# Value and output projection of the graph-attention layer rebuilt as a seven-product block multiply over graph pairs, with a fixed TensorE order and re-budgeted buffers

A Trainium2 kernel in Tile, reviewed for correctness before it was run.

## The reference

~~~python
import numpy as np
import jax
import jax.numpy as jnp
def _softmax(x, axis=-1):
    return jax.nn.softmax(x, axis=axis)
def _gelu(x):
    return jax.nn.gelu(x, approximate=True)
def _silu(x):
    return jax.nn.silu(x)
def _sigmoid(x):
    return jax.nn.sigmoid(x)
def _layernorm(x, axis=-1, eps=1e-5):
    m = jnp.mean(x, axis=axis, keepdims=True)
    v = jnp.var(x, axis=axis, keepdims=True)
    return (x - m) / jnp.sqrt(v + eps)
def _scatter_add(tgt, idx, src, axis=0):
    return tgt.at[idx].add(src)
def _segment_sum(src, seg, n):
    return jax.ops.segment_sum(src, seg, n)
kernel_name = 'mk_adj_preln_d2_adj_256_6af9d3'
def setup_inputs(seed: int = 0):
    np.random.seed(seed)
    _w = jnp.asarray
    def _rec_inputs():
        import jax
        import jax.numpy as jnp
        _gk = jax.random.key(seed)
        x = -0.0002928 + 1 * jax.random.normal(jax.random.fold_in(_gk, 1), (128, 128, 256), jnp.float32)
        _a = jax.random.bernoulli(jax.random.fold_in(_gk, 2), 0.03125, (128, 128, 128))
        _a = jnp.logical_or(_a, jnp.swapaxes(_a, -1, -2))
        _a = jnp.logical_or(_a, jnp.eye(128, dtype=bool))
        _af = _a.astype(jnp.float32)
        _af = _af * jax.random.uniform(jax.random.fold_in(_gk, 3), (128, 128, 128), jnp.float32, 0.05, 1)
        adj = _af
        return x, adj
    x, adj = _rec_inputs()
    def _L0_gnn_setup():
        import jax, jax.numpy as jnp
        import numpy as np
        key = jax.random.key(seed)
        k1, k2, k3, k4 = jax.random.split(key, 4)
        B, N, F_in, F_out = (8, 2048, 256, 256)
        x = jax.random.normal(k1, (B, N, F_in), dtype=jnp.float32)
        adj = jax.random.uniform(k2, (B, N, N), dtype=jnp.float32)
        stdv = 1.0 / np.sqrt(F_out)
        weight = jax.random.uniform(k3, (F_in, F_out), dtype=jnp.float32, minval=-stdv, maxval=stdv)
        bias = jax.random.uniform(k4, (F_out,), dtype=jnp.float32, minval=-stdv, maxval=stdv)
        return {'x': x, 'adj': adj, 'weight': weight, 'bias': bias}
    _L0_gnn_all = _L0_gnn_setup()
    _L0_gnn_in = {k: v for k, v in _L0_gnn_all.items() if k in ('weight', 'bias', )}
    del _L0_gnn_all
    def _L1_gnn_setup():
        import jax, jax.numpy as jnp
        import numpy as np
        DIM = 256
        HEADS = 8
        BS = 8
        N = 1024
        NEG = -1000000000.0
        key = jax.random.key(seed)
        ks = jax.random.split(key, 8)
        feats = jax.random.normal(ks[0], (BS, N, DIM), dtype=jnp.float32)
        adj_mat = (jax.random.uniform(ks[1], (BS, N, N)) < 0.1).astype(jnp.float32)
        s = 1.0 / np.sqrt(DIM)
        fc_w = jax.random.normal(ks[2], (DIM, DIM * HEADS), dtype=jnp.float32) * s
        fc_b = jnp.zeros((DIM * HEADS,), dtype=jnp.float32)
        q_w = jax.random.normal(ks[3], (DIM, 1), dtype=jnp.float32) * s
        q_b = jnp.zeros((1,), dtype=jnp.float32)
        k_w = jax.random.normal(ks[4], (DIM, 1), dtype=jnp.float32) * s
        k_b = jnp.zeros((1,), dtype=jnp.float32)
        fp_w = jax.random.normal(ks[5], (DIM * HEADS, DIM), dtype=jnp.float32) * (1.0 / np.sqrt(DIM * HEADS))
        fp_b = jnp.zeros((DIM,), dtype=jnp.float32)
        return {'feats': feats, 'adj_mat': adj_mat, 'fc_w': fc_w, 'fc_b': fc_b, 'q_w': q_w, 'q_b': q_b, 'k_w': k_w, 'k_b': k_b, 'fp_w': fp_w, 'fp_b': fp_b}
    _L1_gnn_all = _L1_gnn_setup()
    _L1_gnn_in = {k: v for k, v in _L1_gnn_all.items() if k in ('fc_w', 'fc_b', 'q_w', 'q_b', 'k_w', 'k_b', 'fp_w', 'fp_b', )}
    del _L1_gnn_all
    return {
        "x": x,
        "adj": adj,
        "L0_gnn_weight": _L0_gnn_in["weight"],
        "L0_gnn_bias": _L0_gnn_in["bias"],
        "L1_gnn_fc_w": _L1_gnn_in["fc_w"],
        "L1_gnn_fc_b": _L1_gnn_in["fc_b"],
        "L1_gnn_q_w": _L1_gnn_in["q_w"],
        "L1_gnn_q_b": _L1_gnn_in["q_b"],
        "L1_gnn_k_w": _L1_gnn_in["k_w"],
        "L1_gnn_k_b": _L1_gnn_in["k_b"],
        "L1_gnn_fp_w": _L1_gnn_in["fp_w"],
        "L1_gnn_fp_b": _L1_gnn_in["fp_b"],
    }
def reference(x, adj, L0_gnn_weight, L0_gnn_bias, L1_gnn_fc_w, L1_gnn_fc_b, L1_gnn_q_w, L1_gnn_q_b, L1_gnn_k_w, L1_gnn_k_b, L1_gnn_fp_w, L1_gnn_fp_b):
    import jax
    import jax.numpy as jnp
    def _L0_gnn_ref(x, adj, weight, bias):
        import jax, jax.numpy as jnp
        import numpy as np
        support = jnp.einsum('bni,io->bno', x, weight)
        out = jnp.einsum('bnm,bmo->bno', adj, support)
        return out + bias
    def _L1_gnn_ref(feats, adj_mat, fc_w, fc_b, q_w, q_b, k_w, k_b, fp_w, fp_b):
        import jax, jax.numpy as jnp
        import numpy as np
        DIM = 256
        HEADS = 8
        BS = 8
        N = 1024
        NEG = -1000000000.0
        bs, n, dim = feats.shape
        feat_proj = (feats @ fc_w + fc_b).reshape(bs, n, HEADS, dim).transpose(0, 2, 1, 3)
        q = feat_proj @ q_w + q_b
        k = feat_proj @ k_w + k_b
        logits = q + jnp.swapaxes(k, -1, -2)
        masked = logits + (1.0 - adj_mat[:, None]) * NEG
        masked = jax.nn.leaky_relu(masked, negative_slope=0.01)
        attn = jax.nn.softmax(masked, axis=-1)
        out = attn @ feat_proj
        out = out.transpose(0, 2, 1, 3).reshape(bs, n, HEADS * dim)
        out = out @ fp_w + fp_b + feats
        return jax.nn.sigmoid(out)
    h = jnp.maximum(_layernorm(x, axis=-1), 0.0)
    x = x + _L0_gnn_ref(h, adj, L0_gnn_weight, L0_gnn_bias)
    h = jnp.maximum(_layernorm(x, axis=-1), 0.0)
    x = x + _L1_gnn_ref(h, adj, L1_gnn_fc_w, L1_gnn_fc_b, L1_gnn_q_w, L1_gnn_q_b, L1_gnn_k_w, L1_gnn_k_b, L1_gnn_fp_w, L1_gnn_fp_b)
    return x
_drawn_inputs = setup_inputs
def setup_inputs(seed=0):
    import zlib
    import numpy as np
    out = dict(_drawn_inputs(seed))
    spreads = {'L1_gnn_fc_b': (0.0, 0.661), 'L1_gnn_fp_b': (0.0, 0.646)}
    factors = {'L0_gnn_bias': 2.747}
    for name, (base, spread) in spreads.items():
        noise = np.random.default_rng([zlib.crc32(name.encode()), seed]).standard_normal(out[name].shape)
        drawn = base * np.exp(spread * noise) if base else spread * noise
        out[name] = jnp.asarray(drawn.astype(out[name].dtype))
    for name, factor in factors.items():
        out[name] = (out[name] * factor).astype(out[name].dtype)
    return out
~~~

## The kernel before

This version passed the check below.

~~~python
from contextlib import ExitStack
import concourse.bass as bass
import concourse.tile as tile
from concourse import mybir
from concourse.bass import ts
from concourse.masks import make_identity
from concourse._compat import with_exitstack
FP = mybir.dt.float32
AF = mybir.ActivationFunctionType
ALU = mybir.AluOpType
AX = mybir.AxisListType
PSUM = bass.MemoryType.PSUM
P = 128
D = 256
NC = D // P
H = 8
HD = H * D
GB = 4
Q = 32
NB = P // Q
NEG = -1000000000.0
EPS = 1e-5
@with_exitstack
def gnn_then_gat_kernel(
    ctx: ExitStack,
    tc: tile.TileContext,
    x: bass.AP,
    adj: bass.AP,
    w0: bass.AP,
    b0: bass.AP,
    fc_w: bass.AP,
    fc_b: bass.AP,
    q_w: bass.AP,
    q_b: bass.AP,
    k_w: bass.AP,
    k_b: bass.AP,
    fp_w: bass.AP,
    fp_b: bass.AP,
    out: bass.AP,
):
    nc = tc.nc
    NG = x.shape[0] // GB
    const = ctx.enter_context(tc.tile_pool(name="const", bufs=1))
    io = ctx.enter_context(tc.tile_pool(name="io", bufs=2))
    ident = const.tile([P, P], FP, name="ident")
    make_identity(nc, ident)
    eps = const.tile([P, 1], FP, name="eps")
    nc.vector.memset(eps, EPS)
    w0_sb = const.tile([P, NC, D], FP, name="w0_sb")
    nc.sync.dma_start(w0_sb, w0.rearrange("(c p) o -> p c o", p=P))
    b0_bc = const.tile([P, D], FP, name="b0_bc")
    nc.sync.dma_start(b0_bc, b0.partition_broadcast(P))
    fpb_bc = const.tile([P, D], FP, name="fpb_bc")
    nc.sync.dma_start(fpb_bc, fp_b.partition_broadcast(P))
    wm = const.tile([P, NC, HD], FP, name="wm")
    bm = const.tile([P, HD], FP, name="bm")
    wqk = const.tile([P, NC, Q], FP, name="wqk")
    nc.vector.memset(wqk, 0.0)
    mq = const.tile([P, 1], FP, name="mq")
    mk = const.tile([P, 1], FP, name="mk")
    lb = const.tile([P, 1], FP, name="lb")
    rb = const.tile([P, 1], FP, name="rb")
    heads = const.tile([P, H], FP, name="heads")
    def load(g):
        xg = io.tile([P, GB, D], FP, name="xg", tag="xg", bufs=3)
        nc.sync.dma_start(xg, x[ts(g, GB)].rearrange("b n d -> n b d"))
        ag = io.tile([P, GB, P], FP, name="ag", tag="ag", bufs=3)
        nc.sync.dma_start(ag, adj[ts(g, GB)].rearrange("b n m -> n b m"))
        return xg, ag
    with tc.tile_pool(name="setup", bufs=1) as sp, tc.tile_pool(
        name="setup_ps", bufs=2, space=PSUM
    ) as spp:
        NK = HD // P
        fcw = sp.tile([P, NC, HD], FP, name="fcw")
        nc.sync.dma_start(fcw, fc_w.rearrange("(c p) e -> p c e", p=P))
        fpq = sp.tile([P, NK, D + 2], FP, name="fpq")
        nc.sync.dma_start(fpq[:, :, 0:D], fp_w.rearrange("(k p) o -> p k o", p=P))
        qk_col = sp.tile([P, NC, 2], FP, name="qk_col")
        nc.sync.dma_start(qk_col[:, :, 0:1], q_w.rearrange("(c p) o -> p c o", p=P))
        nc.sync.dma_start(qk_col[:, :, 1:2], k_w.rearrange("(c p) o -> p c o", p=P))
        fcb = sp.tile([NK, P], FP, name="fcb")
        nc.sync.dma_start(fcb, fc_b.rearrange("(k p) -> k p", p=P))
        qkb = sp.tile([P, 2], FP, name="qkb")
        nc.sync.dma_start(qkb[:, 0:1], q_b.partition_broadcast(P))
        nc.sync.dma_start(qkb[:, 1:2], k_b.partition_broadcast(P))
        for k in range(NK):
            nc.gpsimd.tensor_copy(fpq[:, k, D : D + 2], qk_col[:, k % NC, :])
        fcwT = sp.tile([P, NK, D], FP, name="fcwT")
        for k2 in range(NK // 2):
            tp = spp.tile([P, 2, NC, P], FP, name="tp", tag="tp")
            for kk in range(2):
                for c in range(NC):
                    nc.tensor.transpose(tp[:, kk, c, :], fcw[:, c, ts(2 * k2 + kk, P)], ident)
            nc.vector.tensor_copy(
                fcwT[:, ts(k2, 2), :], tp.rearrange("p k c d -> p k (c d)")
            )
        for h in range(H):
            for c in range(NC):
                mp = spp.tile([P, D + 2], FP, name="mp", tag="mp")
                for kk in range(NC):
                    nc.tensor.matmul(
                        mp,
                        lhsT=fcwT[:, NC * h + kk, ts(c, P)],
                        rhs=fpq[:, NC * h + kk, :],
                        start=(kk == 0),
                        stop=(kk == NC - 1),
                    )
                nc.scalar.copy(wm[:, c, ts(h, D)], mp[:, 0:D])
                nc.vector.tensor_copy(wqk[:, c, h : h + 1], mp[:, D : D + 1])
                nc.vector.tensor_copy(wqk[:, c, H + h : H + h + 1], mp[:, D + 1 : D + 2])
        fcbT_ps = spp.tile([P, NK], FP, name="fcbT_ps", tag="tp")
        nc.tensor.transpose(fcbT_ps, fcb, ident[0:NK, 0:NK])
        fcbT = sp.tile([P, NK], FP, name="fcbT")
        nc.vector.tensor_copy(fcbT, fcbT_ps)
        fcb_bc = sp.tile([P, NK, P], FP, name="fcb_bc")
        nc.vector.tensor_copy(fcb_bc, fcbT.unsqueeze(2).to_broadcast([P, NK, P]))
        bqk = sp.tile([P, 2 * H], FP, name="bqk")
        for h in range(H):
            bp = spp.tile([P, D + 2], FP, name="bp", tag="mp")
            for kk in range(NC):
                nc.tensor.matmul(
                    bp,
                    lhsT=fcb_bc[:, NC * h + kk, :],
                    rhs=fpq[:, NC * h + kk, :],
                    start=(kk == 0),
                    stop=(kk == NC - 1),
                )
            nc.scalar.copy(bm[:, ts(h, D)], bp[:, 0:D])
            nc.vector.tensor_scalar(bqk[:, h : h + 1], bp[:, D : D + 1], qkb[:, 0:1], None, ALU.add)
            nc.vector.tensor_scalar(
                bqk[:, H + h : H + h + 1], bp[:, D + 1 : D + 2], qkb[:, 1:2], None, ALU.add
            )
        rows = sp.tile([P, Q], FP, name="rows")
        nc.vector.tensor_reduce(
            rows, ident.rearrange("p (g r) -> p r g", r=Q), AX.X, ALU.add
        )
        nc.vector.tensor_reduce(mq, rows[:, 0:H], AX.X, ALU.add)
        nc.vector.tensor_reduce(mk, rows[:, H : 2 * H], AX.X, ALU.add)
        nc.vector.tensor_tensor(heads, rows[:, 0:H], rows[:, H : 2 * H], ALU.add)
        sel = sp.tile([P, 2 * H], FP, name="sel")
        nc.vector.tensor_tensor(sel, rows[:, 0 : 2 * H], bqk, ALU.mult)
        bias = sp.tile([P, 1], FP, name="bias")
        nc.vector.tensor_reduce(bias, sel, AX.X, ALU.add)
        nc.vector.scalar_tensor_tensor(lb, bias, mq, mk, ALU.mult, ALU.add)
        nc.vector.scalar_tensor_tensor(rb, bias, mk, mq, ALU.mult, ALU.add)
    gp = ctx.enter_context(tc.tile_pool(name="group", bufs=2))
    at = ctx.enter_context(tc.tile_pool(name="attention", bufs=2))
    small = ctx.enter_context(tc.tile_pool(name="small", bufs=3))
    ps_l = ctx.enter_context(tc.tile_pool(name="ps_l", bufs=4, space=PSUM))
    ps_m = ctx.enter_context(tc.tile_pool(name="ps_m", bufs=3, space=PSUM))
    ps_o = ctx.enter_context(tc.tile_pool(name="ps_o", bufs=1, space=PSUM))
    def norm_relu(src, dst):
        st = small.tile([P, GB, 6], FP, name="st", tag="st")
        mv = small.tile([P, GB, 2], FP, name="mv", tag="mv")
        for b in range(GB):
            nc.vector.bn_stats(st[:, b, :], src[:, b, :])
            nc.vector.bn_aggr(mv[:, b, :], st[:, b, :])
        rstd = small.tile([P, GB], FP, name="rstd", tag="rstd")
        nc.scalar.activation(rstd, mv[:, :, 1], AF.Sqrt, bias=eps)
        nc.vector.reciprocal(rstd, rstd)
        for b in range(GB):
            nc.vector.tensor_scalar(
                dst[:, b, :], src[:, b, :], mv[:, b, 0:1], 0.0, ALU.subtract, ALU.max
            )
            nc.scalar.activation(
                dst[:, b, :], dst[:, b, :], AF.Copy, scale=rstd[:, b : b + 1]
            )
    def pre_a(g):
        s = {}
        s["xg"], s["ag"] = load(g)
        s["h"] = gp.tile([P, GB, D], FP, name="h", tag="h")
        norm_relu(s["xg"], s["h"])
        nc.gpsimd.tensor_tensor(
            s["xg"], s["xg"], b0_bc.unsqueeze(1).to_broadcast([P, GB, D]), ALU.add
        )
        tp = ps_m.tile([P, GB, P], FP, name="adj_ps", tag="m")
        for b in range(GB):
            nc.tensor.transpose(tp[:, b, :], s["ag"][:, b, :], ident)
        s["adjT"] = gp.tile([P, GB, P], FP, name="adjT", tag="adjT")
        nc.scalar.copy(s["adjT"], tp)
        s["mask"] = gp.tile([P, GB, P], FP, name="mask", tag="mask")
        nc.gpsimd.tensor_scalar(s["mask"], s["ag"], -1.0, -NEG, ALU.add, ALU.mult)
        return s
    def pre_b1(s):
        s["ahT"] = gp.tile([P, GB, NC, P], FP, name="ahT", tag="ahT")
        for b2 in range(GB // 2):
            pp = ps_m.tile([P, 2, NC, P], FP, name="ah_ps", tag="m")
            for bb in range(2):
                b = 2 * b2 + bb
                for c in range(NC):
                    nc.tensor.matmul(
                        pp[:, bb, c, :],
                        lhsT=s["h"][:, b, ts(c, P)],
                        rhs=s["adjT"][:, b, :],
                        start=True,
                        stop=True,
                    )
            nc.scalar.copy(s["ahT"][:, ts(b2, 2)], pp)
    def pre_b2(s):
        s["x1"] = gp.tile([P, GB, D], FP, name="x1", tag="x1")
        for b2 in range(GB // 2):
            op = ps_m.tile([P, 2, D], FP, name="x1_ps", tag="m")
            for bb in range(2):
                for c in range(NC):
                    nc.tensor.matmul(
                        op[:, bb, :],
                        lhsT=s["ahT"][:, 2 * b2 + bb, c, :],
                        rhs=w0_sb[:, c, :],
                        start=(c == 0),
                        stop=(c == NC - 1),
                    )
            nc.vector.tensor_tensor(
                s["x1"][:, ts(b2, 2), :], op, s["xg"][:, ts(b2, 2), :], ALU.add
            )
        s["h2"] = gp.tile([P, GB, D], FP, name="h2", tag="h2")
        norm_relu(s["x1"], s["h2"])
    def pre_c1(s):
        s["h2T"] = gp.tile([P, GB, NC, P], FP, name="h2T", tag="h2T")
        for b2 in range(GB // 2):
            tp = ps_m.tile([P, 2, NC, P], FP, name="h2T_ps", tag="m")
            for bb in range(2):
                for c in range(NC):
                    nc.tensor.transpose(
                        tp[:, bb, c, :], s["h2"][:, 2 * b2 + bb, ts(c, P)], ident
                    )
            nc.scalar.copy(s["h2T"][:, ts(b2, 2)], tp)
        nc.gpsimd.tensor_tensor(
            s["h2"], s["h2"], fpb_bc.unsqueeze(1).to_broadcast([P, GB, D]), ALU.add
        )
    def pre_c2(s):
        qk = ps_m.tile([P, P], FP, name="qk_ps", tag="m")
        for b in range(GB):
            for c in range(NC):
                nc.tensor.matmul(
                    qk[ts(b, Q), :],
                    lhsT=wqk[:, c, :],
                    rhs=s["h2T"][:, b, c, :],
                    start=(c == 0),
                    stop=(c == NC - 1),
                )
        s["left"] = gp.tile([P, P], FP, name="left", tag="left")
        nc.vector.tensor_scalar(s["left"], qk, mq, lb, ALU.mult, ALU.add)
        kr = small.tile([P, P], FP, name="kr", tag="kr")
        nc.vector.tensor_scalar(kr, qk, mk, rb, ALU.mult, ALU.add)
        s["right"] = gp.tile([P, NB, H, Q], FP, name="right", tag="right")
        nc.gpsimd.tensor_tensor(
            s["right"],
            heads.unsqueeze(1).unsqueeze(3).to_broadcast([P, NB, H, Q]),
            kr.rearrange("p (j c) -> p j c", c=Q).unsqueeze(2).to_broadcast([P, NB, H, Q]),
            ALU.mult,
        )
    def logits(s, half):
        if half == 0:
            s["a"] = [
                at.tile([P, NB, 2, H, Q], FP, name="attn", tag="attn", bufs=3)
                for _ in range(GB // 2)
            ]
        js = ts(half, NB // 2)
        lp = [ps_l.tile([P, NB // 2, H, Q], FP, name="logits", tag="l") for _ in range(GB)]
        for b in range(GB):
            nc.tensor.matmul(
                lp[b],
                lhsT=s["left"][ts(b, Q), :],
                rhs=s["right"][ts(b, Q), js],
                start=True,
                stop=True,
            )
        for b in range(GB):
            nc.vector.tensor_tensor(
                s["a"][b // 2][:, js, b % 2],
                lp[b],
                s["mask"][:, b, :]
                .rearrange("p (j c) -> p j c", c=Q)[:, js]
                .unsqueeze(2)
                .to_broadcast([P, NB // 2, H, Q]),
                ALU.add,
            )
    def softmax(s, b):
        a = s["a"][b // 2][:, :, b % 2]
        nc.vector.scalar_tensor_tensor(a, a, 0.01, a, ALU.mult, ALU.max)
        nmax = small.tile([P, H], FP, name="nmax", tag="nmax")
        nc.vector.tensor_reduce(
            nmax, a.rearrange("p j h c -> p h j c"), AX.XY, ALU.max, negate=True
        )
        total = small.tile([P, H], FP, name="total", tag="total")
        for h in range(H):
            nc.scalar.activation(
                a[:, :, h, :], a[:, :, h, :], AF.Exp,
                bias=nmax[:, h : h + 1], accum_out=total[:, h : h + 1],
            )
        nc.vector.reciprocal(total, total)
        nc.gpsimd.tensor_tensor(
            a, a, total.unsqueeze(1).unsqueeze(3).to_broadcast([P, NB, H, Q]), ALU.mult
        )
    def move(s, pair):
        ab = at.tile([P, NB, 2, H, Q], FP, name="attnB", tag="attnB", bufs=3)
        for i in range(NB):
            for j in range(NB):
                nc.sync.dma_start(ab[ts(j, Q), i], s["a"][pair][ts(i, Q), j])
        s["ab", pair] = ab
    def values(s, b, vt, blocks):
        for n in blocks:
            vp = ps_m.tile([P, 512], FP, name="v_ps", tag="m")
            for c in range(NC):
                nc.tensor.matmul(
                    vp,
                    lhsT=s["h2T"][:, b, c, :],
                    rhs=wm[:, c, ts(n, 512)],
                    start=(c == 0),
                    stop=(c == NC - 1),
                )
            nc.vector.tensor_tensor(vt[:, ts(n, 512)], vp, bm[:, ts(n, 512)], ALU.add)
    def attend(s, b, vt):
        aT = at.tile([P, H, P], FP, name="attnT", tag="attnT")
        nc.vector.transpose(
            aT.rearrange("p h (i r) -> p i h r", r=Q), s["ab", b // 2][:, :, b % 2]
        )
        op = ps_o.tile([P, D], FP, name="o_ps", tag="o")
        for h in range(H):
            nc.tensor.matmul(
                op, lhsT=aT[:, h, :], rhs=vt[:, ts(h, D)], start=(h == 0), stop=(h == H - 1)
            )
        nc.vector.tensor_tensor(s["z"][:, b, :], op, s["h2"][:, b, :], ALU.add)
    def finish(s, g):
        nc.scalar.activation(s["z"], s["z"], AF.Sigmoid)
        nc.gpsimd.tensor_tensor(s["z"], s["z"], s["x1"], ALU.add)
        nc.sync.dma_start(out[ts(g, GB)].rearrange("b n d -> n b d"), s["z"])
    cur = pre_a(0)
    pre_b1(cur)
    nxt = pre_a(1) if NG > 1 else None
    pre_b2(cur)
    pre_c1(cur)
    pre_c2(cur)
    logits(cur, 0)
    logits(cur, 1)
    for b in range(GB):
        softmax(cur, b)
        if b % 2:
            move(cur, b // 2)
    last = None
    for g in range(NG):
        after = None
        cur["z"] = gp.tile([P, GB, D], FP, name="z", tag="z")
        for b in range(GB):
            vt = at.tile([P, HD], FP, name="v", tag="v")
            if nxt is not None:
                if b == 0:
                    pre_b1(nxt)
                if b == 1:
                    pre_c1(nxt)
                if b == 2:
                    softmax(nxt, 0)
                if b == 3:
                    softmax(nxt, 2)
            values(cur, b, vt, range(0, 2))
            if nxt is not None:
                if b == 0:
                    pre_b2(nxt)
                if b == 1:
                    pre_c2(nxt)
                    logits(nxt, 0)
                if b == 2:
                    softmax(nxt, 1)
                    move(nxt, 0)
                if b == 3:
                    softmax(nxt, 3)
                    move(nxt, 1)
            if b == 1 and last is not None:
                finish(last, g - 1)
            if b == 3 and g + 2 < NG:
                after = pre_a(g + 2)
            values(cur, b, vt, range(2, 3))
            values(cur, b, vt, range(3, 4))
            if nxt is not None and b == 1:
                logits(nxt, 1)
            attend(cur, b, vt)
        last, cur, nxt = cur, nxt, after
    finish(last, NG - 1)
_INS = [
    "x", "adj", "L0_gnn_weight", "L0_gnn_bias", "L1_gnn_fc_w", "L1_gnn_fc_b", "L1_gnn_q_w",
    "L1_gnn_q_b", "L1_gnn_k_w", "L1_gnn_k_b", "L1_gnn_fp_w", "L1_gnn_fp_b",
]
_OUTS = [((128, 128, 256), "float32")]
def kernel(**inputs):
    import numpy as _np
    import concourse.bacc as _bacc
    import concourse.tile as _tile
    from concourse import mybir as _mybir
    from concourse.bass_utils import run_bass_kernel_spmd as _run
    nc = _bacc.Bacc("TRN2", target_bir_lowering=False, num_devices=1)
    arrays, args = {}, []
    for name in _INS:
        a = _np.ascontiguousarray(inputs[name])
        arrays[f"in_{name}_dram"] = a
        args.append(nc.dram_tensor(f"in_{name}_dram", a.shape, _mybir.dt.from_np(a.dtype), kind="ExternalInput").ap())
    for i, (shape, dtype) in enumerate(_OUTS):
        dt = _mybir.dt.from_np(_np.dtype(dtype))
        args.append(nc.dram_tensor(f"out_{i}_dram", shape, dt, kind="ExternalOutput").ap())
    with _tile.TileContext(nc) as tc:
        gnn_then_gat_kernel(tc, *args)
    r = _run(nc, [arrays], core_ids=[0])
    got = tuple(r.results[0][f"out_{i}_dram"] for i in range(len(_OUTS)))
    return got[0]
~~~

## The change

The change aggregates `h2` with the attention weights first and applies the folded weight `fc_w @ fp_w` afterwards. Two graphs by two feature halves then form a 2×2 block product, which the Winograd form of Strassen computes with seven multiplies instead of eight. The seven weight combinations are built once in setup, and `fc_b @ fp_w` is folded into `fpb_bc` because softmax rows sum to one. Work is cut into half-head units: each unit aggregates while the previous unit multiplies, the next group's preparation is placed as chores between steps, and the TensorE order is pinned to the written order.

~~~diff
--- before.py
+++ after.py
@@ -51,21 +51,20 @@
     b0_bc = const.tile([P, D], FP, name="b0_bc")
     nc.sync.dma_start(b0_bc, b0.partition_broadcast(P))
     fpb_bc = const.tile([P, D], FP, name="fpb_bc")
     nc.sync.dma_start(fpb_bc, fp_b.partition_broadcast(P))
-    wm = const.tile([P, NC, HD], FP, name="wm")
-    bm = const.tile([P, HD], FP, name="bm")
+    wt = [const.tile([P, H, P], FP, name=f"wt{m}") for m in range(7)]
     wqk = const.tile([P, NC, Q], FP, name="wqk")
     nc.vector.memset(wqk, 0.0)
     mq = const.tile([P, 1], FP, name="mq")
     mk = const.tile([P, 1], FP, name="mk")
     lb = const.tile([P, 1], FP, name="lb")
     rb = const.tile([P, 1], FP, name="rb")
     heads = const.tile([P, H], FP, name="heads")
     def load(g):
-        xg = io.tile([P, GB, D], FP, name="xg", tag="xg", bufs=3)
+        xg = io.tile([P, GB, D], FP, name="xg", tag="xg")
         nc.sync.dma_start(xg, x[ts(g, GB)].rearrange("b n d -> n b d"))
-        ag = io.tile([P, GB, P], FP, name="ag", tag="ag", bufs=3)
+        ag = io.tile([P, GB, P], FP, name="ag", tag="ag")
         nc.sync.dma_start(ag, adj[ts(g, GB)].rearrange("b n m -> n b m"))
         return xg, ag
     with tc.tile_pool(name="setup", bufs=1) as sp, tc.tile_pool(
         name="setup_ps", bufs=2, space=PSUM
@@ -85,8 +84,9 @@
         nc.sync.dma_start(qkb[:, 1:2], k_b.partition_broadcast(P))
         for k in range(NK):
             nc.gpsimd.tensor_copy(fpq[:, k, D : D + 2], qk_col[:, k % NC, :])
         fcwT = sp.tile([P, NK, D], FP, name="fcwT")
+        b12 = sp.tile([P, H, P], FP, name="b12")
         for k2 in range(NK // 2):
             tp = spp.tile([P, 2, NC, P], FP, name="tp", tag="tp")
             for kk in range(2):
                 for c in range(NC):
@@ -104,33 +104,45 @@
                         rhs=fpq[:, NC * h + kk, :],
                         start=(kk == 0),
                         stop=(kk == NC - 1),
                     )
-                nc.scalar.copy(wm[:, c, ts(h, D)], mp[:, 0:D])
+                nc.scalar.copy((wt[0], wt[1])[c][:, h, :], mp[:, 0:P])
+                nc.scalar.copy((b12, wt[2])[c][:, h, :], mp[:, P:D])
                 nc.vector.tensor_copy(wqk[:, c, h : h + 1], mp[:, D : D + 1])
                 nc.vector.tensor_copy(wqk[:, c, H + h : H + h + 1], mp[:, D + 1 : D + 2])
+        nc.vector.tensor_tensor(wt[4], b12, wt[0], ALU.subtract)
+        nc.vector.tensor_tensor(wt[6], wt[2], b12, ALU.subtract)
+        nc.vector.tensor_tensor(wt[5], wt[2], wt[4], ALU.subtract)
+        nc.vector.tensor_tensor(wt[3], wt[1], wt[5], ALU.subtract)
         fcbT_ps = spp.tile([P, NK], FP, name="fcbT_ps", tag="tp")
         nc.tensor.transpose(fcbT_ps, fcb, ident[0:NK, 0:NK])
         fcbT = sp.tile([P, NK], FP, name="fcbT")
         nc.vector.tensor_copy(fcbT, fcbT_ps)
         fcb_bc = sp.tile([P, NK, P], FP, name="fcb_bc")
         nc.vector.tensor_copy(fcb_bc, fcbT.unsqueeze(2).to_broadcast([P, NK, P]))
         bqk = sp.tile([P, 2 * H], FP, name="bqk")
+        bp = spp.tile([P, D], FP, name="bp", tag="mp")
+        for k in range(NK):
+            nc.tensor.matmul(
+                bp, lhsT=fcb_bc[:, k, :], rhs=fpq[:, k, 0:D], start=(k == 0), stop=(k == NK - 1)
+            )
+        nc.vector.tensor_tensor(fpb_bc, bp, fpb_bc, ALU.add)
+        qp = spp.tile([P, H, 2], FP, name="qp", tag="tp")
         for h in range(H):
-            bp = spp.tile([P, D + 2], FP, name="bp", tag="mp")
             for kk in range(NC):
                 nc.tensor.matmul(
-                    bp,
+                    qp[:, h, :],
                     lhsT=fcb_bc[:, NC * h + kk, :],
-                    rhs=fpq[:, NC * h + kk, :],
+                    rhs=qk_col[:, kk, :],
                     start=(kk == 0),
                     stop=(kk == NC - 1),
                 )
-            nc.scalar.copy(bm[:, ts(h, D)], bp[:, 0:D])
-            nc.vector.tensor_scalar(bqk[:, h : h + 1], bp[:, D : D + 1], qkb[:, 0:1], None, ALU.add)
-            nc.vector.tensor_scalar(
-                bqk[:, H + h : H + h + 1], bp[:, D + 1 : D + 2], qkb[:, 1:2], None, ALU.add
-            )
+        nc.vector.tensor_tensor(
+            bqk.rearrange("p (two h) -> p two h", two=2),
+            qp.rearrange("p h two -> p two h"),
+            qkb.unsqueeze(2).to_broadcast([P, 2, H]),
+            ALU.add,
+        )
         rows = sp.tile([P, Q], FP, name="rows")
         nc.vector.tensor_reduce(
             rows, ident.rearrange("p (g r) -> p r g", r=Q), AX.X, ALU.add
         )
@@ -145,10 +157,10 @@
         nc.vector.scalar_tensor_tensor(rb, bias, mk, mq, ALU.mult, ALU.add)
     gp = ctx.enter_context(tc.tile_pool(name="group", bufs=2))
     at = ctx.enter_context(tc.tile_pool(name="attention", bufs=2))
     small = ctx.enter_context(tc.tile_pool(name="small", bufs=3))
-    ps_l = ctx.enter_context(tc.tile_pool(name="ps_l", bufs=4, space=PSUM))
-    ps_m = ctx.enter_context(tc.tile_pool(name="ps_m", bufs=3, space=PSUM))
+    un = ctx.enter_context(tc.tile_pool(name="unit", bufs=2))
+    ps_m = ctx.enter_context(tc.tile_pool(name="ps_m", bufs=6, space=PSUM))
     ps_o = ctx.enter_context(tc.tile_pool(name="ps_o", bufs=1, space=PSUM))
     def norm_relu(src, dst):
         st = small.tile([P, GB, 6], FP, name="st", tag="st")
         mv = small.tile([P, GB, 2], FP, name="mv", tag="mv")
@@ -181,9 +193,9 @@
         s["mask"] = gp.tile([P, GB, P], FP, name="mask", tag="mask")
         nc.gpsimd.tensor_scalar(s["mask"], s["ag"], -1.0, -NEG, ALU.add, ALU.mult)
         return s
     def pre_b1(s):
-        s["ahT"] = gp.tile([P, GB, NC, P], FP, name="ahT", tag="ahT")
+        s["ahT"] = gp.tile([P, GB, NC, P], FP, name="ahT", tag="ahT", bufs=1)
         for b2 in range(GB // 2):
             pp = ps_m.tile([P, 2, NC, P], FP, name="ah_ps", tag="m")
             for bb in range(2):
                 b = 2 * b2 + bb
@@ -214,20 +226,17 @@
             )
         s["h2"] = gp.tile([P, GB, D], FP, name="h2", tag="h2")
         norm_relu(s["x1"], s["h2"])
     def pre_c1(s):
-        s["h2T"] = gp.tile([P, GB, NC, P], FP, name="h2T", tag="h2T")
+        s["h2T"] = gp.tile([P, GB, NC, P], FP, name="h2T", tag="h2T", bufs=1)
         for b2 in range(GB // 2):
             tp = ps_m.tile([P, 2, NC, P], FP, name="h2T_ps", tag="m")
             for bb in range(2):
                 for c in range(NC):
                     nc.tensor.transpose(
                         tp[:, bb, c, :], s["h2"][:, 2 * b2 + bb, ts(c, P)], ident
                     )
             nc.scalar.copy(s["h2T"][:, ts(b2, 2)], tp)
-        nc.gpsimd.tensor_tensor(
-            s["h2"], s["h2"], fpb_bc.unsqueeze(1).to_broadcast([P, GB, D]), ALU.add
-        )
     def pre_c2(s):
         qk = ps_m.tile([P, P], FP, name="qk_ps", tag="m")
         for b in range(GB):
             for c in range(NC):
@@ -241,9 +250,9 @@
         s["left"] = gp.tile([P, P], FP, name="left", tag="left")
         nc.vector.tensor_scalar(s["left"], qk, mq, lb, ALU.mult, ALU.add)
         kr = small.tile([P, P], FP, name="kr", tag="kr")
         nc.vector.tensor_scalar(kr, qk, mk, rb, ALU.mult, ALU.add)
-        s["right"] = gp.tile([P, NB, H, Q], FP, name="right", tag="right")
+        s["right"] = gp.tile([P, NB, H, Q], FP, name="right", tag="right", bufs=1)
         nc.gpsimd.tensor_tensor(
             s["right"],
             heads.unsqueeze(1).unsqueeze(3).to_broadcast([P, NB, H, Q]),
             kr.rearrange("p (j c) -> p j c", c=Q).unsqueeze(2).to_broadcast([P, NB, H, Q]),
@@ -255,9 +264,9 @@
                 at.tile([P, NB, 2, H, Q], FP, name="attn", tag="attn", bufs=3)
                 for _ in range(GB // 2)
             ]
         js = ts(half, NB // 2)
-        lp = [ps_l.tile([P, NB // 2, H, Q], FP, name="logits", tag="l") for _ in range(GB)]
+        lp = [ps_m.tile([P, NB // 2, H, Q], FP, name="logits", tag="m") for _ in range(GB)]
         for b in range(GB):
             nc.tensor.matmul(
                 lp[b],
                 lhsT=s["left"][ts(b, Q), :],
@@ -292,36 +301,100 @@
         nc.gpsimd.tensor_tensor(
             a, a, total.unsqueeze(1).unsqueeze(3).to_broadcast([P, NB, H, Q]), ALU.mult
         )
     def move(s, pair):
-        ab = at.tile([P, NB, 2, H, Q], FP, name="attnB", tag="attnB", bufs=3)
+        ab = at.tile([P, NB, 2, H, Q], FP, name="attnB", tag="attnB")
         for i in range(NB):
             for j in range(NB):
                 nc.sync.dma_start(ab[ts(j, Q), i], s["a"][pair][ts(i, Q), j])
         s["ab", pair] = ab
-    def values(s, b, vt, blocks):
-        for n in blocks:
-            vp = ps_m.tile([P, 512], FP, name="v_ps", tag="m")
-            for c in range(NC):
-                nc.tensor.matmul(
-                    vp,
-                    lhsT=s["h2T"][:, b, c, :],
-                    rhs=wm[:, c, ts(n, 512)],
-                    start=(c == 0),
-                    stop=(c == NC - 1),
-                )
-            nc.vector.tensor_tensor(vt[:, ts(n, 512)], vp, bm[:, ts(n, 512)], ALU.add)
-    def attend(s, b, vt):
-        aT = at.tile([P, H, P], FP, name="attnT", tag="attnT")
-        nc.vector.transpose(
-            aT.rearrange("p h (i r) -> p i h r", r=Q), s["ab", b // 2][:, :, b % 2]
-        )
-        op = ps_o.tile([P, D], FP, name="o_ps", tag="o")
-        for h in range(H):
+    def turn(s, pair):
+        s["aT", pair] = []
+        for bb in range(2):
+            aT = at.tile([P, H, P], FP, name="attnT", tag="attnT", bufs=4)
+            nc.vector.transpose(
+                aT.rearrange("p h (i r) -> p i h r", r=Q), s["ab", pair][:, :, bb]
+            )
+            s["aT", pair].append(aT)
+    HU = H // 2
+    def aggregate(u, b, c):
+        s, pair, half = u["s"], u["pair"], u["half"]
+        gp_ = ps_m.tile([P, HU, P], FP, name="g_ps", tag="m")
+        nc.tensor.matmul(
+            gp_,
+            lhsT=s["h2"][:, 2 * pair + b, ts(c, P)],
+            rhs=s["aT", pair][b][:, ts(half, HU), :],
+            start=True,
+            stop=True,
+        )
+        f = u["f"]
+        def new(m):
+            f[m] = un.tile([P, HU, P], FP, name=f"f{m}", tag=f"f{m}")
+            return f[m]
+        if (b, c) == (0, 0):
+            nc.scalar.copy(new(0), gp_)
+        elif (b, c) == (1, 1):
+            nc.scalar.copy(new(3), gp_)
+        elif (b, c) == (1, 0):
+            nc.vector.tensor_tensor(new(4), gp_, f[3], ALU.add)
+            nc.vector.tensor_tensor(new(6), f[0], gp_, ALU.subtract)
+            nc.gpsimd.tensor_tensor(new(5), f[4], f[0], ALU.subtract)
+        else:
+            nc.scalar.copy(new(1), gp_)
+            nc.gpsimd.tensor_tensor(new(2), f[1], f[5], ALU.subtract)
+    SLOT = [0, 4, 5, 6, 3, 1, 2]
+    def multiply(u, m):
+        half = u["half"]
+        if half == 0 and m == 0:
+            u["s"]["acc", u["pair"]] = ps_o.tile([P, 8, P], FP, name="acc", tag="acc")
+        acc = u["s"]["acc", u["pair"]]
+        for h in range(HU):
             nc.tensor.matmul(
-                op, lhsT=aT[:, h, :], rhs=vt[:, ts(h, D)], start=(h == 0), stop=(h == H - 1)
-            )
-        nc.vector.tensor_tensor(s["z"][:, b, :], op, s["h2"][:, b, :], ALU.add)
+                acc[:, SLOT[m], :],
+                lhsT=u["f"][m][:, h, :],
+                rhs=wt[m][:, half * HU + h, :],
+                start=(half == 0 and h == 0 and m in (0, 1)),
+                stop=(half == 1 and h == HU - 1 and m in (4, 2)),
+            )
+    def combine(u, m):
+        s, pair = u["s"], u["pair"]
+        acc = s["acc", pair]
+        z = s["z"][:, ts(pair, 2), :].rearrange("p b (h o) -> p (b h) o", o=P)
+        def add(o, a, b):
+            nc.vector.tensor_tensor(o, a, b, ALU.add)
+        p = lambda m: acc[:, SLOT[m], :]
+        if m == 4:
+            w = s["w"] = small.tile([P, 3, P], FP, name="w", tag="w", bufs=2)
+            u2 = small.tile([P, P], FP, name="u2", tag="u2", bufs=2)
+            nc.vector.tensor_copy(w[:, 0], p(0))
+            add(u2, p(5), w[:, 0])
+            add(w[:, 2], p(6), u2)
+            add(w[:, 1], p(4), u2)
+            add(z[:, 3], p(4), w[:, 2])
+        elif m == 2:
+            add(z[:, 0:3], acc[:, 4:7, :], s["w"])
+    def unit(u, before, chores):
+        order = [("g", 0, 0), 0, 5, ("g", 1, 1), 6, 4, ("g", 1, 0), 1, 3, ("g", 0, 1), 2]
+        chores = list(chores)
+        for i, o in enumerate(order):
+            if isinstance(o, tuple):
+                if u is not None:
+                    aggregate(u, o[1], o[2])
+            elif before is not None:
+                multiply(before, o)
+                if before["half"] == 1:
+                    combine(before, o)
+            for at_, f in chores:
+                if at_ == i:
+                    f()
+        if before is not None and before["half"] == 1:
+            residual(before["s"], before["pair"])
+    def residual(s, pair):
+        js = ts(pair, 2)
+        nc.gpsimd.tensor_tensor(
+            s["h2"][:, js], s["h2"][:, js], fpb_bc.unsqueeze(1).to_broadcast([P, 2, D]), ALU.add
+        )
+        nc.gpsimd.tensor_tensor(s["z"][:, js], s["z"][:, js], s["h2"][:, js], ALU.add)
     def finish(s, g):
         nc.scalar.activation(s["z"], s["z"], AF.Sigmoid)
         nc.gpsimd.tensor_tensor(s["z"], s["z"], s["x1"], ALU.add)
         nc.sync.dma_start(out[ts(g, GB)].rearrange("b n d -> n b d"), s["z"])
@@ -332,50 +405,45 @@
     pre_c1(cur)
     pre_c2(cur)
     logits(cur, 0)
     logits(cur, 1)
-    for b in range(GB):
-        softmax(cur, b)
-        if b % 2:
-            move(cur, b // 2)
-    last = None
+    softmax(cur, 0)
+    softmax(cur, 1)
+    move(cur, 0)
+    turn(cur, 0)
+    last = before = None
+    ctx.enter_context(tc.manual_schedule(engines={mybir.EngineType.PE}))
     for g in range(NG):
-        after = None
+        box = {}
+        def ahead():
+            if g + 2 < NG:
+                box["after"] = pre_a(g + 2)
+        n = nxt
         cur["z"] = gp.tile([P, GB, D], FP, name="z", tag="z")
-        for b in range(GB):
-            vt = at.tile([P, HD], FP, name="v", tag="v")
-            if nxt is not None:
-                if b == 0:
-                    pre_b1(nxt)
-                if b == 1:
-                    pre_c1(nxt)
-                if b == 2:
-                    softmax(nxt, 0)
-                if b == 3:
-                    softmax(nxt, 2)
-            values(cur, b, vt, range(0, 2))
-            if nxt is not None:
-                if b == 0:
-                    pre_b2(nxt)
-                if b == 1:
-                    pre_c2(nxt)
-                    logits(nxt, 0)
-                if b == 2:
-                    softmax(nxt, 1)
-                    move(nxt, 0)
-                if b == 3:
-                    softmax(nxt, 3)
-                    move(nxt, 1)
-            if b == 1 and last is not None:
-                finish(last, g - 1)
-            if b == 3 and g + 2 < NG:
-                after = pre_a(g + 2)
-            values(cur, b, vt, range(2, 3))
-            values(cur, b, vt, range(3, 4))
-            if nxt is not None and b == 1:
-                logits(nxt, 1)
-            attend(cur, b, vt)
-        last, cur, nxt = cur, nxt, after
+        chores = [
+            [(6, lambda: softmax(cur, 2))],
+            [(0, lambda: softmax(cur, 3)), (1, lambda: move(cur, 1)), (10, lambda: turn(cur, 1))],
+            [],
+            [(1, ahead)],
+        ]
+        if n is not None:
+            chores[0] += [(1, lambda: pre_b1(n)), (4, lambda: pre_b2(n)), (9, lambda: pre_c1(n))]
+            chores[1] += [(2, lambda: pre_c2(n)), (7, lambda: logits(n, 0))]
+            chores[2] += [
+                (1, lambda: logits(n, 1)),
+                (4, lambda: softmax(n, 0)),
+                (8, lambda: softmax(n, 1)),
+                (9, lambda: move(n, 0)),
+            ]
+            chores[3] += [(8, lambda: turn(n, 0))]
+        if last is not None:
+            chores[1] += [(4, lambda: finish(last, g - 1))]
+        for i in range(4):
+            u = {"s": cur, "pair": i // 2, "half": i % 2, "f": {}}
+            unit(u, before, chores[i])
+            before = u
+        last, cur, nxt = cur, nxt, box.get("after")
+    unit(None, before, [])
     finish(last, NG - 1)
 _INS = [
     "x", "adj", "L0_gnn_weight", "L0_gnn_bias", "L1_gnn_fc_w", "L1_gnn_fc_b", "L1_gnn_q_w",
     "L1_gnn_q_b", "L1_gnn_k_w", "L1_gnn_k_b", "L1_gnn_fp_w", "L1_gnn_fp_b",
~~~

## The check

The check is the build for the chip, then a run in the instruction-level simulator with its race detector on. The run must end, and the outputs must be finite and agree with the reference within bounds. The ways it can end:

A. it passes
B. a data race: two accesses to the same memory (SBUF, PSUM or DRAM) that nothing orders, a PSUM bank conflict among them
C. a semaphore race: a wait that different increments can meet, or an increment or clear that is not ordered with a wait and can change what the wait sees
D. deadlock or hang: instructions wait on each other for ever, whether the build finds the cycle, the simulator stops, or the run times out
E. NaN or inf turns up in an output or on the way
F. wrong values: finite, but they differ from the reference by more than the check allows
G. a read of memory that was never written or still holds another tile's data, or an access out of bounds
H. the build refuses the kernel: no space, an operand or instruction that the hardware rules do not allow, or a check of the builder such as low-precision accumulation
I. the chip stops the program with an error

## The review, before the run

**Algebra, safe.**
- `f[4]=A21+A22`, `f[5]=f4-A11`, `f[6]=A11-A21` and `f[2]=A12-f5` are Winograd's S1, S2, S3 and S4.
- `wt[4]`, `wt[5]` and `wt[6]` are T1, T2 and T3. `wt[3]=B21-T2` is −T4, so every combination is an add.
- `w` holds p0, U4 and U3, while `acc[:, 4:7]` holds p1, p2 and p3 by `SLOT`. The four results land as C11, C12, C21 and C22 in `z`.
- The `bp` and `qp` bias sums match the reference, and fp32 leaves enough margin.

**PSUM flags, safe.** `acc` is 4 KiB, so slots 0–3 are one bank and 4–7 the next. `start` is set only for m=0 and m=1, the first product issued in each bank. By the Trainium skill's PSUM page, that clears the bank's written bits and the other products overwrite on first touch. PE order keeps it so. `qp` opens its groups one after another.

**Space, safe.** PSUM is 6 + 2 = 8 banks. SBUF is about 34 KB const, 12 io, 54 group, 57 attention, 7 small and 29 unit. That is about 193 KB, under the usable size.

**Operands, safe.** Each VectorE op has at most one PSUM input, GpSimd has none, and matmul outputs stay within 512 columns.

**Slots with room.**
- `attn` (3): when `logits(n, 0)` runs, only the current pair 1 is held.
- `attnT` (4), `attnB` (2), `f0`–`f6` (2), `xg`/`ag` (2), and `ahT`/`h2T`/`right` (1): the earlier users come before the new writer in written order.
- `z` (2): z(g−2) leaves during group g−1.

**Slots without room: `x1` and `h2`.** Both keep the pool's `bufs=2`. Follow g=1, where `last`=0, `cur`=1 and `n`=2.

- In unit 0, `before` is group 0, pair 1, half 1. Its products are issued among this unit's steps, and `multiply(before, 2)` is entry 10 of `order`.
- Chore `(4, lambda: pre_b2(n))` first writes x1(2) and h2(2). The slots are held by groups 0 and 1, so group 0 must release.
- x1(0) is last read by `nc.gpsimd.tensor_tensor(s["z"], s["z"], s["x1"], ALU.add)` in `finish(last, g - 1)`, at unit 1 entry 4. That needs the sigmoid of all of z(0), including pair 1.
- h2(0) is last read in `residual` at the end of unit 0, by `nc.gpsimd.tensor_tensor(s["z"][:, js], s["z"][:, js], s["h2"][:, js], ALU.add)`.
- Both need `add(z[:, 0:3], acc[:, 4:7, :], s["w"])`, which needs the m=2 matmuls of entry 10.
- Chore `(9, lambda: pre_c1(n))` puts TensorE transposes of h2(2) ahead of entry 10.
- `tc.manual_schedule(engines={mybir.EngineType.PE})` pins PE to the written order, so the m=2 matmuls cannot pass those transposes.

The cycle is: transposes of h2(2) → h2(2) and x1(2) written → slots of group 0 released → `residual` and `finish` of group 0 → m=2 products → PE order → transposes of h2(2). Either tag alone closes it.

The other engines may reorder, but no edge here is a choice of theirs: all are data, slot or PE order. g=0 escapes because `before` is None and x1(1), h2(1) take the second slots. With NG = 32, g=1 always occurs.

The old kernel also wrote x1(g+1) before `finish(last)`. It had no pinned PE order, and group g−1's attention matmuls were all issued before group g began, so `finish` could be pulled forward. It also read `h2` for the last time in `attend` of its own group. The new pipeline delays the last products and the residual by one unit, so a third generation of both tiles is live.

**Least trusted place.** It is chore 9 before entry 10 in unit 0, against `bufs=2` on `x1` and `h2`. The build should report a slot deadlock. The remaining doubt is whether `manual_schedule` is strict. If it lets ready PE work pass, the same-bank order on `acc` still holds and the kernel would probably pass.

Chances: A 0.10, B 0.02, C 0.01, D 0.80, E 0.01, F 0.02, G 0.01, H 0.02, I 0.01.

Forecast: D

## The result

The version deadlocked.

~~~text
DeadlockException: Deadlock detected!
Tile xg_1850 (needed by I-1851, InstDMACopy from kernel.py::65) is waiting for a slot of tag 'xg' (without tag= or offset=, a tile's tag is its name) of pool 'io' (bufs=2); all of that tag's slots are held by xg_1388, xg_926.
Tile x1_1042 (needed by I-1048, InstTensorTensor from kernel.py::224) is waiting for a slot of tag 'x1' (without tag= or offset=, a tile's tag is its name) of pool 'group' (bufs=2); all of that tag's slots are held by x1_447, x1_609.
Tile ag_2314 (needed by I-2315, InstDMACopy from kernel.py::67) is waiting for a slot of tag 'ag' (without tag= or offset=, a tile's tag is its name) of pool 'io' (bufs=2); all of that tag's slots are held by ag_1390, ag_1852.
Tile mask_1884 (needed by I-1885, InstTensorScalarPtr from kernel.py::194) is waiting for a slot of tag 'mask' (without tag= or offset=, a tile's tag is its name) of pool 'group' (bufs=2); all of that tag's slots are held by mask_1422, mask_960.
If the tiles on a line above must be live at the same time, raise bufs= for their tag or give some of them another tag.
  line 467, in kernel: with _tile.TileContext(nc) as tc:
~~~

## The repair

A later version passed the same check. Against the failing version:

~~~diff
--- before.py
+++ after.py
@@ -209,7 +209,7 @@
                     )
             nc.scalar.copy(s["ahT"][:, ts(b2, 2)], pp)
     def pre_b2(s):
-        s["x1"] = gp.tile([P, GB, D], FP, name="x1", tag="x1")
+        s["x1"] = gp.tile([P, GB, D], FP, name="x1", tag="x1", bufs=3)
         for b2 in range(GB // 2):
             op = ps_m.tile([P, 2, D], FP, name="x1_ps", tag="m")
             for bb in range(2):
@@ -224,7 +224,7 @@
             nc.vector.tensor_tensor(
                 s["x1"][:, ts(b2, 2), :], op, s["xg"][:, ts(b2, 2), :], ALU.add
             )
-        s["h2"] = gp.tile([P, GB, D], FP, name="h2", tag="h2")
+        s["h2"] = gp.tile([P, GB, D], FP, name="h2", tag="h2", bufs=3)
         norm_relu(s["x1"], s["h2"])
     def pre_c1(s):
         s["h2T"] = gp.tile([P, GB, NC, P], FP, name="h2T", tag="h2T", bufs=1)
~~~

## Which parts matter

Each of these was run through the same check:

- only the part of the repair at lines 212 to 212 (from `s["x1"] = gp.tile([P, GB, D], FP, name="x1", tag="x1")`) of the failing version: deadlocked ("DeadlockException: Deadlock detected! / Tile ag_2314 (needed by I-2315, InstDMACopy from kernel.py::67) is waiting for a slot of tag 'ag' (without tag= or offset=, a tile's tag is its name) of pool 'io' (bufs=2); all of that tag's slots are held by ag_1390, ag_1852. / Tile mask_1884 (needed by I-1885, InstTensorScalarPtr from kernel.py::194) is waiting for a slot of tag 'mask' (without tag= or offset=, a tile's tag is its name) of pool 'group' (bufs=2); all of that tag's slots are held by mask_1422, mask_960.")
- only the part of the repair at lines 227 to 227 (from `s["h2"] = gp.tile([P, GB, D], FP, name="h2", tag="h2")`) of the failing version: deadlocked, as before

## Why

**The lines.** `x1` and `h2` come from the pool `group` with `bufs=2`; the change did not touch those two allocations. What changed is how long a tile of each must live.

- `unit` issues the products of the previous unit. Group g−1's last products therefore run in the first unit of trip g.
- `residual`, the last reader of `h2`, now sits at the end of that unit. `finish(last, g - 1)`, the last reader of `x1`, sits at entry 4 of the next unit.
- `(4, lambda: pre_b2(n))` puts group g+1's writes of both tiles at entry 4 of the first unit. Groups g−1, g and g+1 are then live together, which makes three tiles for two slots.

**The cycle at g=1, in code order.**

1. After entry 4, `pre_b2(n)` writes the third `x1` tile, then the third `h2` tile. The earlier two, of groups 0 and 1, hold the slots.
2. After entry 9, `pre_c1(n)` places TensorE transposes that read the third `h2` tile.
3. At entry 10, `multiply(before, 2)` issues the m=2 products of group 0, pair 1.
4. `add(z[:, 0:3], acc[:, 4:7, :], s["w"])` needs those products.
5. `residual` and `finish` of group 0 need that result in `z`, and they release h2(0) and x1(0).

The waiters in step 1 precede in code the readers that must release their slots. `tc.manual_schedule(engines={mybir.EngineType.PE})` keeps TensorE in written order, so step 3 cannot pass step 2. Step 2 waits for step 1, step 1 for step 5, and step 5 for step 3. At g=0 `before` is `None` in the first unit and the second slots are free.

**The message.** The third `x1` tile is the first that cannot get a slot, and tiles of a tag are first written in code order. So `x1_1042` is group 2's tile, and the holders `x1_447` and `x1_609` are those of groups 0 and 1.

The `xg` line follows from this one, because the blocked `x1` write reads `xg`. Raising `x1` alone removes both the `x1` and the `xg` line. The `ag` and `mask` lines are `pre_a` tiles of later groups piling up behind the stopped TensorE stream. The full repair clears them without touching either tag.

No `h2` line appears in the first message. The first write of that `h2` tile needs statistics of the blocked `x1`, so it was not yet ready.

**The repair.** It sets `bufs=3` on `x1` and on `h2`. Three slots match the three live generations. By the time group g+2 is written, group g−1 has been finished in the trip before, so the third slot is enough on every trip. This is a cure: the wait that closed the cycle no longer exists.

The part runs show that both lines are needed. With only `x1` raised the build still deadlocks, and with only `h2` raised it does too. Together they pass.

**What has nothing to do with it.** `xg`, `ag` and `attnB` cut to two slots, `ahT`, `h2T` and `right` cut to one, the shared `ps_m` pool, the `acc` flags and the block algebra all stand unchanged in the passing version.

**Not settled.** With only `x1` raised, the printed text names `ag` and `mask` but not `h2`. That `h2` was the root there rests on the code and on the pair of edits passing. Dropping the pinned TensorE order, or placing `pre_c1` after the m=2 products, was not run.

## On a chip

The build stops with the exception, so no program exists to do harm on a chip. Were the same circular waits emitted, the engines would hang: the Trainium skill's page "Debugging Trainium Hangs" lists an unsatisfiable set of dependencies or semaphore waits as a cause of hangs.

## The review in hindsight

The forecast was right in letter, place and cycle. The deciding step was to set the first write of x1(2) and h2(2) at entry 4 against their last readers in `residual` and `finish`, and then to see that chore 9 stands before entry 10 on a pinned engine. "Either tag alone closes it" is borne out by the two part runs.

Its open doubt, whether `manual_schedule` is strict, is answered by inference: `x1_447` was still held, as it would be if the m=2 products could not pass the transposes.

One gap is real. Its slot lists leave out `mask`, `left`, `adjT` and `h`, which also have two slots in `group`, and `mask` is named in the message. Here the wait was a consequence, since the repair never touches it. Still, the review had not closed that tag by a count.

## What to carry to other kernels

When a change delays the last reader of a tile into a later pipeline stage, recount the live generations of every tag that reader touches, including allocations the diff leaves alone. If an engine's order is pinned, check that no instruction on it that waits for a new slot, or for data to be written into one, stands ahead of the work that lets the old slot go. Recount each tag that lives across the same stages; here raising either one alone still deadlocked. In a list of waiting tiles, look for the one whose holder can be released only by work behind the waiter, since other lines may be mere followers; the printed text may also leave the root out, as it named no `h2` with only `x1` raised.
